# A change to a kernel

A Trainium2 kernel in raw Bass. Each change is traced through the code before it is run; then its result is given, and at the end why.

## The inputs

The reference program's inputs, by name, type and shape:

~~~text
x: float32 [6250, 256]
src: int32 [206250]
dst: int32 [206250]
edge_attr_16: float32 [206250, 16]
edge_attr_4: float32 [206250, 4]
edge_weight: float32 [206250]
L0_gnn_W_self: float32 [256, 256]
L0_gnn_W_neighbor: float32 [256, 256]
L0_gnn_bias: float32 [256]
L1_gnn_W_up0: float32 [64, 64]
L1_gnn_W_up1: float32 [64, 64]
L1_gnn_M1: float32 [16, 64]
L1_gnn_M2: float32 [64, 64]
L1_gnn_M3: float32 [64, 64]
L1_gnn_M4: float32 [64, 256]
L1_gnn_W_lin0: float32 [64, 64]
L1_gnn_W_lin1: float32 [64, 64]
L1_gnn_Wsc0: float32 [64, 64]
L1_gnn_Wsc1: float32 [64, 64]
L1_gnn_Wc0: float32 [64, 5]
L1_gnn_Wc1: float32 [64, 4]
L1_gnn_WB0: float32 [64, 64]
L1_gnn_WB1: float32 [64, 64]
L1_gnn_gamma0: float32 [64]
L1_gnn_beta0: float32 [64]
L1_gnn_gamma1: float32 [64]
~~~

## The kernel

This version passes the check below. Parts that the changes do not touch are left out, as marked.

~~~python
from contextlib import ExitStack
import concourse.bass as bass
from concourse import mybir
F32 = mybir.dt.float32
I32 = mybir.dt.int32
BF16 = mybir.dt.bfloat16
ALU = mybir.AluOpType
ACT = mybir.ActivationFunctionType
AX_X = mybir.AxisListType.X
ds = bass.ds
P = 128
N = 6250
E = 206250
D = 256
C = 64
R = 16
EPS = 1e-5
G = 4
SC = P * G
NU = -(-E // (2 * SC))
NSC = 2 * NU
EPAD = NU * 2 * SC
ETAIL = E - (NU - 1) * 2 * SC
ROUNDS = NU // 2
SROWS = NSC // 4
WU = 128
W = 32
GC = 32
GE = GC * P
DW = 7
WG = 136
HB = -(-N // P)
CW = HB * DW
U = 18
NPER = 9
VU = U + GE // (2 * SC)
OFF = NPER * GE // (2 * SC)
LEFT = NU - NPER * VU
R1 = (NPER * U + LEFT) // 2
DC = NPER * GC
DROWS = OFF // 2
TR = 125
NTR = N // TR
BUILDS = (2, 3, 2, 3, 2, 3, 2, 3, 2, 3, 2, 3, 2, 0, 0, 0, 0, 0)
STEPS = (2, 1, 2, 1, 2, 1, 2, 1, 2, 1, 2, 1, 1, 1, 0, 1, 0, 1)
# ... lines 46 to 50 left out
T = 50
# ... lines 52 to 56 left out
HN = H * P
NT = T - 1
PAIRS = (2, 4, 4, 4, 4, 4, 2, 1)
BN = 320
# ... lines 61 to 68 left out
HALF = -(-N // WU)
PASSES = (2 * HALF, -(-N // W))
def bc(ap, axis, n):
    ap = ap.unsqueeze(axis)
# ... lines 73 to 79 stand in the diff
    x2_tab = nc.dram_tensor("x2_tab", [NPAD, D], F32).ap()
# ... lines 81 to 105 stand in the diff
        return tab[ds(t * P, n * P), :].rearrange("(t p) d -> p t d", p=P)
    with ExitStack() as ctx:
        def sb(name, shape, dt=F32):
            return ctx.enter_context(nc.sbuf_tensor(name, shape, dt))
        def sem(name):
            return ctx.enter_context(nc.semaphore(name))
        acc = sb("acc", [P, 4, NPAD])
        work = sb("work", [P, T * D + 2560])
        mlp = sb("mlp", [P, 2560])
        ident = sb("ident", [P, P])
        ones = sb("ones", [P, P])
        win = sb("win", [P, W])
        ws_sb = sb("ws_sb", [P, 2, D])
        wn_sb = sb("wn_sb", [P, 2, D])
        bias_sb = sb("bias_sb", [P, D])
        edge_sb = sb("edge_sb", [P, 1664])
        m1_sb = sb("m1_sb", [P, 4, P])
        m2_sb = sb("m2_sb", [P, P])
        m3_sb = sb("m3_sb", [P, P])
# ... lines 125 to 148 left out
        ps = ctx.enter_context(nc.psum_tensor("ps", [P, 8, 512], F32))
        X = acc[:, 2:4, :].rearrange("p q n -> p (q n)").rearrange("p (t d) -> p t d", d=D)
        s_zx = sem("s_zx")
        s_zw = sem("s_zw")
# ... lines 153 to 159 stand in the diff
        s_sq = sem("s_sq")
        s_lnt = sem("s_lnt")
# ... lines 162 to 167 left out
        s_chk = sem("s_chk")
        s_chk_ps = sem("s_chk_ps")
# ... lines 170 to 183 stand in the diff
        wts2 = [(wn_sb[:, :, :], w_nb.rearrange("(k p) n -> p k n", p=P))]
        m4v = m4.rearrange("h (b c) -> h b c", b=4)
        for lo in range(2):
            r = slice(lo * C, (lo + 1) * C)
            wts += [(m2_sb[r, r], m2), (m3_sb[r, r], m3)]
# ... lines 189 to 208 left out
        with nc.Block() as block:
            @block.sync
            def _(sp):
# ... lines 212 to 221 left out
                full = (SROWS - 1) * 4 * SC
# ... lines 223 to 227 left out
                for i in (q, q + 1):
                    sp.dma_start(chk_i[SROWS - 1:SROWS, i, 0:r], dst[E - r:E].unsqueeze(0)).then_inc(s_chk_in, 16)
                    sp.dma_start(chk_i[SROWS - 1:SROWS, i, r:SC], dst[E - (SC - r):E].unsqueeze(0)).then_inc(s_chk_in, 16)
                with nc.allow_non_contiguous_dma(reason="one number in 512"):
                    sp.dma_start(base0_i[:, 0:NSC - 1], dst[0:(NSC - 2) * SC + 1:SC].unsqueeze(0)).then_inc(s_chk_in, 16)
                    sp.dma_start(cb_i, dst[0:(DC - 1) * P + 1:P].unsqueeze(0)).then_inc(s_chk_in, 16)
                sp.dma_start(base0_i[:, NSC - 1:NSC], dst[E0:E0 + 1].unsqueeze(0)).then_inc(s_chk_in, 16)
                for c in range(NCH):
# ... lines 236 to 253 stand in the diff
                nc.gpsimd.memset(ident[:, :], 0.0).then_inc(s_id, 1)
                nc.gpsimd.memset(ones[:, :], 1.0).then_inc(s_id, 1)
                pool.wait_ge(s_id, 3)
                nc.gpsimd.affine_select(out=ident[:, :], in_=ident[:, :], compare_op=ALU.not_equal, fill=1.0, base=0,
# ... lines 258 to 263 left out
                for to, of in wts2:
                    pool.dma_start(to, of).then_inc(s_wts2, 16)
                nc.gpsimd.memset(acc[:, 0:2, :], 0.0).then_inc(s_acc0, 1)
# ... lines 267 to 278 stand in the diff
                    nc.scalar.activation(rstd[:, t0:t0 + TC], lnt[:, 5, :], ACT.Sqrt, bias=eps_sb[:, 0:1],
                                         scale=1.0 / D).then_inc(s_sq, 1)
                    act.wait_ge(s_nb, c + 1)
                    with act.Fori(0, 2) as i:
                        for m in range(TC // 2):
                            t = i * (TC // 2) + (t0 + m)
                            nc.scalar.activation(row(h_st[:, ds(t, 1), :]), row(X[:, ds(t, 1), :]), ACT.Relu,
                                                 bias=nbias[:, ds(t, 1)], scale=rstd[:, ds(t, 1)]).then_inc(s_h, 1)
            @block.vector
            def _(dve):
                count = [0]
                def step(ins):
                    count[0] += 1
                    ins.then_inc(s_v0, 1)
# ... lines 293 to 301 stand in the diff
                    t0 = c * TC
                    dve.wait_ge(s_xin[c], 16 * (1 + (c == NCH - 1 and c * TC < T - 2)))
                    with dve.Fori(0, 2) as i:
                        for m in range(TC // 2):
                            t = i * (TC // 2) + (t0 + m)
                            nc.vector.bn_stats(row(mv[:, ds(t, 1), :]), row(X[:, ds(t, 1), :])).then_inc(s_bn, 1)
# ... lines 308 to 314 left out
                first, high, low, bad = (small[0:SROWS, 4 * k:4 * k + 4] for k in range(4))
# ... lines 316 to 402 left out
        def row_of(tab, u):
            return tab[ds(u, 1), :, :].rearrange("o p n -> (o p) n")
        def passes(eng, layer):
            return eng.value_load(npass[0:1, layer:layer + 1], min_val=1, max_val=PASSES[layer])
        s_turn = sem("s_turn")
        flat23 = acc[:, 2:4, :].rearrange("p q n -> p (q n)")
        tail = work[:, T * D:T * D + 2560]
        A = flat23[:, 0:HB * WG].rearrange("p (h w) -> p h w", w=WG)
# ... lines 411 to 417 stand in the diff
        x1o = mlp[:, 1792:2048]
        hot_u = tail[:, 0:2048].rearrange("p (s k w) -> p s k w", s=2, k=8)
        edge_i = tail[0:3 * GC, 2048:2176].bitcast(I32)
        edge_w = tail[0:3 * GC, 2048:2176]
        edge_d = tail[0:2 * GC, 2176:2304].bitcast(I32)
        edge_f = tail[0:3 * GC, 2304:2432]
        rel_d = tail[0:2 * GC, 2432:2560]
        hot_lo = edge_sb[:, 0:512].bitcast(BF16).rearrange("p (b w n) -> p b w n", b=2, w=4)
# ... lines 426 to 434 stand in the diff
        sums_ps = [ps[:, 6 + s, 0:2 * WU] for s in range(2)]
        tile_ps = ps[:, MISC, 0:D]
# ... lines 437 to 439 left out
        done_sems = []
        edge_scope = ctx.enter_context(ExitStack())
# ... lines 442 to 449 stand in the diff
        hot1 = [edge_sem(f"hot1_{s}") for s in range(2)]
        added1 = [edge_sem(f"added1_{s}") for s in range(2)]
        rel1 = edge_sem("rel1")
        base1 = edge_sem("base1")
# ... lines 454 to 464 stand in the diff
        chunk_hot, chunk_ps, chunk_added = edge_sem("chunk_hot"), edge_sem("chunk_ps"), edge_sem("chunk_added")
        a_read, a_zero, dense_done, dense_added = edge_sem("a_read"), edge_sem("a_zero"), edge_sem("dense_done"), edge_sem("dense_added")
        UP = U // 2
        NG = NPER + 1
        NH = DC + 1
        B_SUM = [sum(BUILDS[:i]) for i in range(U + 1)]
        V_SUM = [sum(STEPS[:i]) for i in range(U + 1)]
# ... lines 472 to 493 stand in the diff
                    sp.dma_start(ht_in[0:TR, :], h_tab[ds(t * TR, TR), :]).then_inc(tile_in, 16)
                def load_group(g, turn):
                    sp.wait_ge(group_f, turn)
                    for r in range(2):
                        sp.dma_start(edge_i[r * GC:(r + 1) * GC, :], edges_of(src, g)).then_inc(group_in, 16)
                    sp.dma_start(edge_w[2 * GC:3 * GC, :], edges_of(weight, g)).then_inc(group_in, 16)
                    sp.dma_start(edge_d[GC:2 * GC, :], edges_of(dst, g)).then_inc(group_in, 16)
                with sp.Fori(0, passes(sp, 0)) as pz:
# ... lines 502 to 512 stand in the diff
                                n = TILED.index(i) + 1
                                load_tile(k * len(TILED) + n, pz * NTR + k * len(TILED) + n)
# ... lines 515 to 523 stand in the diff
                        load_tile(t, pz * NTR + t)
                    sp.sem_inc(settled1, 1)
            @block.gpsimd
            def _(pool):
# ... lines 528 to 534 stand in the diff
                            for g in range(G):
# ... lines 536 to 548 stand in the diff
                    pool.wait_ge(settled1, pz * 4 + 4)
                    pool.sem_inc(s_turn, 1)
                    pool.dma_reset()
                    for s in range(2):
                        for j in range(2):
                            pool.sem_clear(got1[s][j])
                    pool.sem_inc(fresh1, 1)
            @block.scalar
            def _(act):
# ... lines 558 to 560 left out
                def pieces(k, c):
                    act.wait_ge(chunk_lo, pz * NH + k * GC + c + 1)
                    for w in range(3):
                        last = nc.scalar.activation(hot_lo[:, c % 2, w, :], hot_lo[:, c % 2, 3, :], ACT.Copy,
# ... lines 565 to 578 left out
                def third(b, turn, half):
                    act.wait_ge(r3_stored[b], half * 16)
                    act.wait_ge(z3_ready, turn + 1)
                    nc.scalar.activation(r3_1[:, b, :], ps[:, ZA, :], ACT.Silu).then_inc(r3_ready, 1)
                def store_tile(t, turn):
                    act.wait_ge(tile_x1, turn + 1)
                    act.dma_start(x1_tab[ds(t * TR, TR), :], x1o[0:TR, :]).then_inc(x1_stored, 16)
                zero(0, HB)
                with act.Fori(0, passes(act, 0)) as pz:
# ... lines 588 to 603 stand in the diff
                    def steps(k, m):
                        turn = pz * NU + k * VU + (m + 2)
                        first_two(turn, m % 2, turn - 2)
                    def rest(k, m):
                        turn = pz * NU + k * VU + m
                        half = pz * (NU // 2) + k * (VU // 2) + m // 2
# ... lines 610 to 648 left out
                        act.wait_ge(r3_stored[b], pz * (8 * NU) + 8 * NU)
                    act.wait_ge(x1_stored, pz * (16 * NTR) + 16 * NTR)
# ... lines 651 to 683 stand in the diff
                    if j == 0:
                        pe.wait_ge(hot1[s], use + 1)
                        pe.wait_ge(added1[s], use)
                    for g in range(G):
                        q = j * G + g
                        for half in range(2):
                            mm = nc.tensor.matmul(sums_ps[s][:, half * WU:(half + 1) * WU], rows_1[:, s, q, half * P:(half + 1) * P],
                                                  hot_u[:, s, q, :], start=(q == 0 and half == 0), stop=(q == 7 and half == 1))
                    mm.then_inc(summed1[s][j], 1)
                def chunk(k, c):
                    pe.wait_ge(chunk_hot, pz * NH + k * GC + (c + 1))
                    pe.wait_ge(chunk_added, (pz * NPER + k) * GC + c)
                    for w in range(3):
                        mm = nc.tensor.matmul(a_ps, hot_lo[:, c % 2, w, :], hot_col[:, c % 2, 0:CW], start=(w == 0), stop=(w == 2))
                    mm.then_inc(chunk_ps, 1)
                def dense(k, i):
# ... lines 700 to 702 left out
                    for h in range(H_SUM[i], H_SUM[i + 1]):
                        for half in range(2):
                            mm = nc.tensor.matmul(dense_ps[:, half, :], h_st[:, h, half * P:(half + 1) * P], A[:, h, :],
                                                  start=(h == 0 and half == 0), stop=(h == HB - 1 and half == 1))
                    mm.then_inc(a_read, 1)
                    if i == U - 1:
                        pe.sem_inc(dense_done, 1)
                def tile_a(turn):
                    pe.wait_ge(tile_in, turn * 32 + 32)
                    pe.wait_ge(tile_x1, turn)
                    for b in range(2):
                        mm = nc.tensor.transpose(tile_ps[:, b * P:b * P + TR], ht_in[0:TR, b * P:(b + 1) * P], ident[0:TR, 0:TR])
# ... lines 715 to 723 stand in the diff
                    nc.tensor.transpose(cols_ps, edge_f, ident[0:3 * GC, 0:3 * GC]).then_inc(group_tp, 1)
# ... lines 725 to 741 stand in the diff
                        for i in range(U):
                            use = pz * R1 + k * UP + i // 2
                            k9 = k * UP + i // 2
# ... lines 745 to 747 left out
                            for j in range(2):
                                m = V_SUM[i] + j
                                if j < STEPS[i]:
                                    step_a(k, m)
                                for _ in range(spot[2 * j]):
                                    chunk(k, c)
                                    c += 1
# ... lines 755 to 762 stand in the diff
                                    tile_a(tile)
                                if j == 0 and HIS[i]:
                                    dense(k, i)
                                if j == 0 and i == S_FROM + 2:
                                    pe.wait_ge(tile_x1, pz * NTR + k * len(TILED) + (len(TILED) + 1))
# ... lines 768 to 773 left out
                    for e in range(LEFT):
                        use, k9 = pz * R1 + (NPER * UP + e // 2), NPER * UP + e // 2
# ... lines 776 to 778 left out
                        elif e == 2:
                            pe.wait_ge(r2_ready, pz * NU + (NU - 1))
                            second(pz * NU + (NU - 1))
                        if e < 2:
                            step_b(NPER, e)
                        else:
                            pe.wait_ge(r3_ready, pz * NU + (NU - LEFT + e))
# ... lines 786 to 792 stand in the diff
                        tile_b(tile)
# ... lines 794 to 811 stand in the diff
                def add(u, use, i, order=None):
                    s = i % 2
                    b = dve.value_load(base_i[0:1, ds(u * 2, 1)], min_val=0, max_val=N - 1)
# ... lines 815 to 818 left out
                    to = acc[:, 0:2, ds(b, WU)]
# ... lines 820 to 826 left out
                def chunk_add(k, c):
# ... lines 828 to 833 left out
                    to = A[:, :, ds(o, DW)]
                    nc.vector.tensor_tensor(to, to, a_ps.rearrange("p (h w) -> p h w", w=DW), ALU.add).then_inc(chunk_added, 1)
                def dense_add(k):
                    b = dve.value_load(gb_i[0:1, ds(k, 1)], min_val=0, max_val=N - 1)
                    dve.wait_ge(dense_done, pz * NPER + k + 1)
# ... lines 839 to 848 stand in the diff
                    mid, n = slice(GC, 2 * GC), turn * 7
                    nc.vector.tensor_scalar(edge_i[0:GC, :], edge_i[0:GC, :], P - 1, None, ALU.bitwise_and).then_inc(group_step, 1)
# ... lines 851 to 879 left out
                def tile_ht_copy(turn):
                    dve.wait_ge(tile_tp, turn + 1)
# ... lines 882 to 890 stand in the diff
                    dve.wait_ge(base1, n)
# ... lines 892 to 896 left out
                with dve.Fori(0, passes(dve, 0)) as pz:
# ... lines 898 to 912 stand in the diff
                            u = start + (k * U + i)
# ... lines 914 to 916 left out
                            use_next = pz * R1 + k * UP + (i + 1) // 2
                            if i >= 1:
                                add(u - 1, pz * R1 + k * UP + (i - 1) // 2, i - 1, pz * NPER + k if i == 1 else None)
                            for j in range(2):
                                for b in range(2):
                                    for _ in range(spot[2 * j + b]):
                                        if c + 1 < GC:
                                            chunk_one(k, c + 1)
# ... lines 925 to 934 stand in the diff
                                    if i == S_FROM + 1:
                                        group_rows(pz * NG + k + 1)
                                    if i == S_FROM + 2:
                                        group_columns(pz * NG + k + 1)
# ... lines 939 to 946 stand in the diff
                        use = pz * R1 + (NPER * UP + e // 2)
                        u = NU - LEFT + e
                        tile = pz * NTR + (NTR - LEFT + e)
# ... lines 950 to 959 stand in the diff
                    dve.wait_ge(added1[1], pz * R1 + R1)
                    n = pz * 5 + 3
                    nc.vector.tensor_scalar(base_f[:, :], base_f[:, :], float(WU), None, ALU.add).then_inc(base1, 1)
# ... lines 963 to 969 left out
        def edge_syms(ph):
            return dict(
# ... lines 972 to 976 left out
                hot=[sem(f"hot{ph}_{s}") for s in range(2)],
# ... lines 978 to 983 left out
        def load_units(sp, S, edge_views, rads, edge_used):
            def load(u, pz, k, s):
                use = pz * ROUNDS + k
                for j in range(2):
                    sp.wait_ge(S["got"][s][j], k * (16 * G))
                sp.dma_start(idx[:, s, :].rearrange("p (j g) -> p j g", g=G), unit_of(src_u, u)).then_inc(S["idx"][s], 16)
                for used in edge_used:
                    sp.wait_ge(used[s], use)
                for to, view in edge_views:
                    sp.dma_start(to[:, s, :].rearrange("p (j g) -> p j g", j=2), unit_of(view, u)).then_inc(S["edge"][s], 16)
                sp.wait_ge(S["rad_used"][s], use)
                for to, of in rads(u, s):
                    sp.dma_start(to, of).then_inc(S["rad"][s], 16)
# ... lines 997 to 1005 left out
        def gather_units(pool, S, table, taken, waiters):
            with pool.Fori(0, passes(pool, 1)) as pz:
                with pool.Fori(0, ROUNDS) as k:
                    for s in range(2):
                        use = pz * ROUNDS + k
                        pool.wait_ge(S["idx"][s], use * 16 + 16)
                        for j in range(2):
                            pool.wait_ge(taken[s][j], use)
                            pool.sem_inc(s_turn, 1)
                            for g in range(G):
                                q = j * G + g
                                pool.indirect_dma_start(
                                    out=rows_g[:, s, q, :], out_offset=None, in_=table,
                                    in_offset=bass.IndirectOffsetOnAxis(ap=idx[:, s, q:q + 1], axis=0),
# ... lines 1020 to 1075 left out
        before = [sum(PAIRS[:c]) for c in range(CHUNKS + 1)]
# ... lines 1077 to 1422 left out
        with nc.Block() as block:
# ... lines 1424 to 1426 left out
                def load(i, m):
                    sp.dma_start(h2s[m], h2v[:, :, ds(i, 1), :].rearrange("p h o d -> p (h o) d")).then_inc(u_h2[m], 16)
# ... lines 1429 to 1532 left out
            def _(dve):
# ... lines 1534 to 1578 left out
                count = [1]
# ... lines 1580 to 1613 left out
                for i, group in enumerate(groups[4:], 4):
                    if not NCH <= i < NCH + POOL:
# ... lines 1616 to 1632 stand in the diff
        args[arg] = nc.dram_tensor("in_" + name, a.shape, mybir.dt.from_np(a.dtype), kind="ExternalInput").ap()
    args["out"] = nc.dram_tensor("out_0", (N, D), F32, kind="ExternalOutput").ap()
    build(nc, **args)
    r = run_bass_kernel_spmd(nc, [arrays], core_ids=[0])
    return r.results[0]["out_0"]
~~~

## The check

Each version is built for the chip and then run in the instruction-level simulator with its race detector on. The run must end, and the outputs must be finite and agree with the reference within bounds. A version can fail by a data race, a semaphore race, a deadlock, NaN or inf, wrong values, a read of memory that it has not written, or a refusal by the build. The simulator fills memory that was never written with NaN and refuses most reads of bytes that still belong to an earlier tile.

## Change 1, to the kernel above

~~~diff
--- before.py
+++ after.py
@@ -73,7 +73,7 @@
     shape = list(ap.shape)
     shape[axis] = n
     return ap.to_broadcast(shape)
-def build(nc, x, src, dst, attr16, attr4, weight, w_self, w_nb, bias, w_up0, w_up1, m1, m2, m3, m4,
+def build(nc, x, src, dst, attr16, attr4, weight, rec, w_self, w_nb, bias, w_up0, w_up1, m1, m2, m3, m4,
           w_lin0, w_lin1, w_sc0, w_sc1, wc0, wc1, w_b0, w_b1, gamma0, beta0, gamma1, out):
     h_tab = nc.dram_tensor("h_tab", [NPAD, D], F32).ap()
     up_tab = nc.dram_tensor("up_tab", [NPAD, D], F32).ap()
@@ -81,25 +81,14 @@
     h2t_tab = nc.dram_tensor("h2t_tab", [P, T * D], F32).ap()
     x1_tab = nc.dram_tensor("x1_tab", [NPAD, D], F32).ap()
     r_tab = nc.dram_tensor("r_tab", [NU, P, 4 * P], F32).ap()
-    src_tail = nc.dram_tensor("src_tail", [2 * SC], I32).ap()
-    dst_tail = nc.dram_tensor("dst_tail", [2 * SC], I32).ap()
-    w_tail = nc.dram_tensor("w_tail", [2 * SC], F32).ap()
-    a4_tail = nc.dram_tensor("a4_tail", [2 * SC, 4], F32).ap()
-    a16_tail = nc.dram_tensor("a16_tail", [2 * SC, R], F32).ap()
-    tails = ((src_tail, src), (dst_tail, dst), (w_tail, weight), (a4_tail, attr4), (a16_tail, attr16))
+    def units(full):
+        if len(full.shape) == 1:
+            return full.rearrange("(u j p g) -> u p j g", j=2, p=P, g=G)
+        return full.rearrange("(u j p g) f -> u p j (g f)", j=2, p=P, g=G)
     E0 = (NU - 1) * 2 * SC
-    def units(full, tail):
-        if len(full.shape) == 1:
-            return (full[0:E0].rearrange("(u j p g) -> u p j g", j=2, p=P, g=G),
-                    tail.rearrange("(j p g) -> p j g", j=2, p=P))
-        return (full[0:E0, :].rearrange("(u j p g) f -> u p j (g f)", j=2, p=P, g=G),
-                tail.rearrange("(j p g) f -> p j (g f)", j=2, p=P))
-    src_u, dst_u, w_u = units(src, src_tail), units(dst, dst_tail), units(weight, w_tail)
-    a4_u, a16_u = units(attr4, a4_tail), units(attr16, a16_tail)
+    src_u, dst_u, a4_u = units(src), units(dst), units(attr4)
     def unit_of(view, u):
-        if isinstance(u, int) and u == NU - 1:
-            return view[1]
-        return view[0][ds(u, 1), :, :, :].rearrange("o p j g -> (o p) j g")
+        return view[ds(u, 1), :, :, :].rearrange("o p j g -> (o p) j g")
     def row(ap):
         return ap.rearrange("p o n -> p (o n)")
     def rows(tab, t, n):
@@ -153,7 +142,6 @@
         s_xin = [sem(f"s_xin{c}") for c in range(NCH)]
         s_wts = sem("s_wts")
         s_wts2 = sem("s_wts2")
-        s_tail = sem("s_tail")
         s_chk_in = sem("s_chk_in")
         s_v0 = sem("s_v0")
         s_ln = sem("s_ln")
@@ -170,14 +158,12 @@
         h_st = work[:, 0:T * D].rearrange("p (t d) -> p t d", d=D)
         chk = mlp[0:SROWS, 0:4 * SC].rearrange("p (q e) -> p q e", q=4)
         chk_i = chk.bitcast(I32)
-        cst = work[:, T * D:T * D + 8 * R]
-        neg = work[:, T * D + 8 * R:T * D + 8 * R + 8].bitcast(I32)
         win_i = work[:, T * D + 256:T * D + 256 + CW].bitcast(I32)
         chk_c = mlp[0:DROWS, 0:4 * SC].rearrange("p (q e) -> p q e", q=4 * SC // P).bitcast(I32)
         cb_i = mlp[0:1, 2048:2048 + DC].bitcast(I32)
         cb_f, off_f = (work[0:1, T * D + 640 + k * DC:T * D + 640 + (k + 1) * DC] for k in range(2))
         zeros = acc[:, 0, 0:(NPAD - N) * D // P]
-        wts = [(ws_sb[:, :, :], w_self.rearrange("(k p) n -> p k n", p=P)), (bias_sb[0:1, :], bias.unsqueeze(0))]
+        wts = [(ws_sb[:, :, :], w_self.rearrange("(k p) n -> p k n", p=P)), (bias_sb[:, :], bias.unsqueeze(0).to_broadcast([P, D]))]
         for g in range(8):
             q, half = g // 2, g % 2
             wts.append((m1_sb[g * R:(g + 1) * R, q, half * C:(half + 1) * C], m1))
@@ -236,18 +222,10 @@
                     for t0 in (c * TC, c * TC + TC // 2):
                         sp.wait_ge(s_h, t0 + TC // 2)
                         sp.dma_start(rows(h_tab, t0, TC // 2), h_st[:, t0:t0 + TC // 2, :]).then_inc(s_hst, 16)
-                    if c == 0:
-                        sp.wait_ge(s_tail, 16 * len(tails))
-                        for tab, of in tails:
-                            if len(tab.shape) == 1:
-                                sp.dma_start(tab[0:ETAIL].unsqueeze(0), of[E0:E].unsqueeze(0)).then_inc(s_tail, 16)
-                            else:
-                                sp.dma_start(tab[0:ETAIL, :], of[E0:E, :]).then_inc(s_tail, 16)
                 sp.wait_ge(s_acc0, 1)
                 sp.dma_start(x1_tab[N:NPAD, :].rearrange("n d -> (n d)").rearrange("(p f) -> p f", p=P), zeros).then_inc(s_wts, 16)
                 sp.wait_ge(s_wts, 16 * len(wts) + 16)
                 sp.wait_ge(s_hst, 32 * NCH)
-                sp.wait_ge(s_tail, 32 * len(tails))
             @block.gpsimd
             def _(pool):
                 nc.gpsimd.iota(win_i, pattern=[[1, CW]], base=0, channel_multiplier=0).then_inc(s_id, 1)
@@ -267,12 +245,6 @@
                 pool.wait_ge(s_wts2, 16 * len(wts2))
             @block.scalar
             def _(act):
-                act.wait_ge(s_zw, 1)
-                for tab, of in tails:
-                    flat = tab if len(tab.shape) == 1 else tab.rearrange("e f -> (e f)")
-                    n = 1 if len(tab.shape) == 1 else tab.shape[1]
-                    fill = neg if tab is dst_tail else cst[:, 0:8].bitcast(I32) if tab is src_tail else cst[:, 0:8 * n]
-                    act.dma_start(flat.rearrange("(p f) -> p f", p=P), fill).then_inc(s_tail, 16)
                 for c in range(NCH):
                     t0 = c * TC
                     act.wait_ge(s_ln, c + 1)
@@ -293,9 +265,9 @@
                     dve.wait_ge(s_v0, count[0])
                 step(nc.vector.memset(X[:, T - 2:T, :], 0.0))
                 dve.sem_inc(s_zx, 1)
-                for to, value in ((m1_sb[:], 0.0), (m2_sb[:], 0.0), (m3_sb[:], 0.0), (bias_sb[:, :], 0.0), (cst, 0.0), (neg, -1)):
-                    nc.vector.memset(to, value).then_inc(s_v0, 1)
-                count[0] += 6
+                for to in (m1_sb[:], m2_sb[:], m3_sb[:]):
+                    nc.vector.memset(to, 0.0).then_inc(s_v0, 1)
+                count[0] += 3
                 step(nc.vector.memset(eps_sb[:, :], EPS))
                 dve.sem_inc(s_zw, 1)
                 for c in range(NCH):
@@ -411,7 +383,6 @@
         rows_1 = flat23[:, 6664:10760].rearrange("p (s k d) -> p s k d", s=2, k=8)
         r3_1 = flat23[:, 10760:11784].rearrange("p (s n) -> p s n", s=2)
         xt_in, ht_in, hT = (flat23[:, 11784 + k * D:11784 + (k + 1) * D] for k in range(3))
-        attr_t = flat23[:, 12552:12680]
         r1 = mlp[:, 0:512]
         r2 = mlp[:, 512:1536].rearrange("p (s n) -> p s n", s=2)
         attr = mlp[:, 1536:1792].rearrange("p (s n) -> p s n", s=2)
@@ -426,9 +397,8 @@
         hot_col = edge_sb[:, 512:856].bitcast(BF16).rearrange("p (b n) -> p b n", b=2)
         first_d = edge_sb[0:2 * GC, 856:857]
         rel_1 = edge_sb[:, 864:872]
-        idx_1 = edge_sb[:, 872:896].bitcast(I32).rearrange("p (s k) -> p s k", s=3)
-        dsti_1 = edge_sb[:, 896:912].bitcast(I32).rearrange("p (s k) -> p s k", s=2)
-        wgt = edge_sb[:, 912:928].rearrange("p (s k) -> p s k", s=2)
+        rec_1 = edge_sb[:, 1120:1192].rearrange("p (s k) -> p s k", s=3)
+        rec_i = rec_1.bitcast(I32)
         cols = edge_sb[:, 928:1088].rearrange("p (a c) -> p a c", a=5)
         w_bf = edge_sb[:, 1088:1120].bitcast(BF16).rearrange("p (a c) -> p a c", a=2)
         ZA, ZB, S2B, AB, MISC, IOTA = 0, 1, 2, 3, 4, 5
@@ -442,8 +412,7 @@
         def edge_sem(name):
             done_sems.append(edge_scope.enter_context(nc.semaphore(name)))
             return done_sems[-1]
-        idx_in = [edge_sem(f"idx_in{n}") for n in range(3)]
-        dst_in = [edge_sem(f"dst_in{s}") for s in range(2)]
+        rec_in = [edge_sem(f"rec_in{n}") for n in range(3)]
         got1 = [[edge_sem(f"got1_{s}{j}") for j in range(2)] for s in range(2)]
         chunk_lo = edge_sem("chunk_lo")
         summed1 = [[edge_sem(f"summed1_{s}{j}") for j in range(2)] for s in range(2)]
@@ -454,11 +423,11 @@
         settled1 = edge_sem("settled1")
         fresh1 = edge_sem("fresh1")
         attr_in = [edge_sem(f"attr_in{b}") for b in range(2)]
-        attr_tp, attr_copied, z1_ready, r1_ready, z2_ready, r2_ready, z3_ready, r3_ready = (
-            edge_sem(n) for n in ("attr_tp", "attr_copied", "z1_ready", "r1_ready", "z2_ready", "r2_ready", "z3_ready", "r3_ready"))
+        z1_ready, r1_ready, z2_ready, r2_ready, z3_ready, r3_ready = (
+            edge_sem(n) for n in ("z1_ready", "r1_ready", "z2_ready", "r2_ready", "z3_ready", "r3_ready"))
         r3_stored = [edge_sem(f"r3_stored{b}") for b in range(2)]
-        tile_in, tile_tp, tile_ht, tile_self, tile_x1, x1_stored = (
-            edge_sem(n) for n in ("tile_in", "tile_tp", "tile_ht", "tile_self", "tile_x1", "x1_stored"))
+        tile_in, tile_tp, tile_ht, tile_self, tile_xb, tile_x1, x1_stored = (
+            edge_sem(n) for n in ("tile_in", "tile_tp", "tile_ht", "tile_self", "tile_xb", "tile_x1", "x1_stored"))
         group_in, group_step, group_f, group_tp, group_cols = (
             edge_sem(n) for n in ("group_in", "group_step", "group_f", "group_tp", "group_cols"))
         column_step = edge_sem("column_step")
@@ -472,22 +441,20 @@
         H_SUM = [sum(HIS[:i]) for i in range(U + 1)]
         def edges_of(tab, g):
             return tab[ds(g * GE, GE)].rearrange("(c e) -> c e", e=P)
-        IDX_USES = [(2 * R1 - n + 2) // 3 for n in range(3)]
+        REC_USES = [(2 * R1 - n + 2) // 3 for n in range(3)]
         with nc.Block() as block:
             @block.sync
             def _(sp):
-                def load_idx(u, k9, i):
-                    for j in range(2):
-                        sp.wait_ge(got1[(i + 1) % 2][j], k9 * (16 * G))
-                    sp.dma_start(idx_1[:, i % 3, :].rearrange("p (j g) -> p j g", g=G), unit_of(src_u, u)).then_inc(idx_in[i % 3], 16)
-                def load(u, use, i):
-                    s = i % 2
-                    sp.wait_ge(hot1[s], use)
-                    sp.dma_start(dsti_1[:, s, :].rearrange("p (j g) -> p j g", g=G), unit_of(dst_u, u)).then_inc(dst_in[s], 16)
-                    sp.dma_start(wgt[:, s, :].rearrange("p (j g) -> p j g", g=G), unit_of(w_u, u)).then_inc(dst_in[s], 16)
+                def load_rec(u, k9, use, i):
+                    if i >= 3:
+                        sp.wait_ge(hot1[(i + 1) % 2], use)
+                        sp.sem_inc(s_turn, 1)
+                        for j in range(2):
+                            sp.wait_ge(got1[(i + 1) % 2][j], k9 * (16 * G))
+                    sp.dma_start(rec_i[:, i % 3, :], row_of(rec, u)).then_inc(rec_in[i % 3], 16)
                 def load_attr(w, b, turn):
-                    sp.wait_ge(attr_tp, turn - 1)
-                    sp.dma_start(attr[:, b, :].rearrange("p (j n) -> p j n", j=2), unit_of(a16_u, w)).then_inc(attr_in[b], 16)
+                    sp.wait_ge(z1_ready, turn - 1)
+                    sp.dma_start(attr[:, b, :], row_of(attr16, w)).then_inc(attr_in[b], 16)
                 def load_tile(t, turn):
                     sp.wait_ge(tile_x1, turn)
                     sp.dma_start(xt_in[0:TR, :], x[ds(t * TR, TR), :]).then_inc(tile_in, 16)
@@ -502,11 +469,12 @@
                     sp.wait_ge(fresh1, pz)
                     sp.sem_inc(s_turn, 1)
                     start = sp.value_load(start_i[0:1, 0:1], min_val=0, max_val=OFF)
-                    sp.dma_start(idx_1[:, 0, :].rearrange("p (j g) -> p j g", g=G), unit_of(src_u, start)).then_inc(idx_in[0], 16)
+                    for i in range(3):
+                        load_rec(start + i, 0, 0, i)
                     with sp.Fori(0, NPER) as k:
                         for i in range(U):
-                            load_idx(start + (k * U + (i + 1)), k * UP + i // 2, i + 1)
-                            load(start + (k * U + i), pz * R1 + k * UP + i // 2, i)
+                            done = k * UP + i // 2 + 1
+                            load_rec(start + (k * U + (i + 3)), done, pz * R1 + done, i + 3)
                             for m in range(V_SUM[i], V_SUM[i + 1]):
                                 load_attr(k * VU + (m + 3), (m + 3) % 2, pz * NU + k * VU + (m + 3))
                             if i in TILED:
@@ -515,9 +483,9 @@
                             if i == S_FROM:
                                 load_group(k + 1, pz * NG + k + 1)
                     for e in range(LEFT):
-                        if e + 1 < LEFT:
-                            load_idx(NU - LEFT + e + 1, NPER * UP + e // 2, e + 1)
-                        load(NU - LEFT + e, pz * R1 + (NPER * UP + e // 2), e)
+                        if e + 3 < LEFT:
+                            done = NPER * UP + e // 2 + 1
+                            load_rec(NU - LEFT + e + 3, done, pz * R1 + done, e + 3)
                         if e == 0:
                             load_attr(NU - 1, (NU - 1) % 2, pz * NU + (NU - 1))
                         t = NTR - LEFT + e
@@ -528,7 +496,7 @@
                 with pool.Fori(0, passes(pool, 0)) as pz:
                     def gather(use, n, i):
                         s = i % 2
-                        pool.wait_ge(idx_in[i % 3], n * 16 + 16)
+                        pool.wait_ge(rec_in[i % 3], n * 16 + 16)
                         for j in range(2):
                             pool.wait_ge(summed1[s][j], use)
                             pool.sem_inc(s_turn, 1)
@@ -536,13 +504,13 @@
                                 q = j * G + g
                                 pool.indirect_dma_start(
                                     out=rows_1[:, s, q, :], out_offset=None, in_=h_tab,
-                                    in_offset=bass.IndirectOffsetOnAxis(ap=idx_1[:, i % 3, q:q + 1], axis=0),
+                                    in_offset=bass.IndirectOffsetOnAxis(ap=rec_i[:, i % 3, q:q + 1], axis=0),
                                 ).then_inc(got1[s][j], 16)
                     with pool.Fori(0, R1 // 3) as k:
                         for i in range(6):
-                            gather(pz * R1 + k * 3 + i // 2, pz * IDX_USES[i % 3] + k * 2 + i // 3, i)
+                            gather(pz * R1 + k * 3 + i // 2, pz * REC_USES[i % 3] + k * 2 + i // 3, i)
                     for e in range(4):
-                        gather(pz * R1 + (R1 // 3 * 3 + e // 2), pz * IDX_USES[e % 3] + (R1 // 3 * 2 + e // 3), e)
+                        gather(pz * R1 + (R1 // 3 * 3 + e // 2), pz * REC_USES[e % 3] + (R1 // 3 * 2 + e // 3), e)
                     for s in range(2):
                         for j in range(2):
                             pool.wait_ge(got1[s][j], 16 * G * R1)
@@ -588,16 +556,15 @@
                     act.wait_ge(fresh1, pz)
                     act.sem_inc(s_turn, 1)
                     for w in range(2):
-                        act.dma_start(attr[:, w, :].rearrange("p (j n) -> p j n", j=2), unit_of(a16_u, w)).then_inc(attr_in[w], 16)
+                        act.dma_start(attr[:, w, :], row_of(attr16, w)).then_inc(attr_in[w], 16)
                     for r in range(2):
                         act.dma_start(edge_i[r * GC:(r + 1) * GC, :], src[0:GE].rearrange("(c e) -> c e", e=P)).then_inc(group_in, 16)
                     act.dma_start(edge_w[2 * GC:3 * GC, :], weight[0:GE].rearrange("(c e) -> c e", e=P)).then_inc(group_in, 16)
                     act.dma_start(edge_d[GC:2 * GC, :], dst[0:GE].rearrange("(c e) -> c e", e=P)).then_inc(group_in, 16)
                     act.dma_start(xt_in[0:TR, :], x[0:TR, :]).then_inc(tile_in, 16)
                     act.dma_start(ht_in[0:TR, :], h_tab[0:TR, :]).then_inc(tile_in, 16)
-                    act.wait_ge(attr_tp, pz * NU + 1)
-                    act.dma_start(attr[:, 0, :].rearrange("p (j n) -> p j n", j=2), unit_of(a16_u, 2)).then_inc(attr_in[0], 16)
                     act.wait_ge(z1_ready, pz * NU + 1)
+                    act.dma_start(attr[:, 0, :], row_of(attr16, 2)).then_inc(attr_in[0], 16)
                     nc.scalar.activation(r1, ps[:, ZA, :], ACT.Silu).then_inc(r1_ready, 1)
                     first_two(pz * NU + 1, 1, pz * NU)
                     store_tile(0, pz * NTR)
@@ -651,33 +618,27 @@
                     act.sem_inc(settled1, 1)
             @block.tensor
             def _(pe):
-                def turn_attr(b, turn, half):
+                def first(b, half, r3_before):
                     pe.wait_ge(attr_in[b], half * 16 + 16)
-                    nc.tensor.transpose(ps[:, ZB, 0:P], attr[:, b, :], ident[:, :]).then_inc(attr_tp, 1)
-                def first(turn, r3_before):
-                    pe.wait_ge(attr_copied, turn + 1)
                     pe.wait_ge(r3_ready, r3_before)
                     for q in range(4):
-                        mm = nc.tensor.matmul(ps[:, ZA, q * P:(q + 1) * P], m1_sb[:, q, :], attr_t, start=True, stop=True)
+                        mm = nc.tensor.matmul(ps[:, ZA, q * P:(q + 1) * P], m1_sb[:, q, :], attr[:, b, :], start=True, stop=True)
                     mm.then_inc(z1_ready, 1)
                 def second(turn):
                     pe.wait_ge(r1_ready, turn + 1)
+                    pe.wait_ge(r2_ready, turn)
                     nc.tensor.matmul(ps[:, ZB, :], m2_sb[:, :], r1, start=True, stop=True).then_inc(z2_ready, 1)
                 def third(b, turn):
                     pe.wait_ge(r2_ready, turn + 1)
                     nc.tensor.matmul(ps[:, ZA, :], m3_sb[:, :], r2[:, b, :], start=True, stop=True).then_inc(z3_ready, 1)
                 def step_a(k, m):
                     turn = pz * NU + k * VU + (m + 2)
-                    first(turn, turn - 2)
+                    first(m % 2, pz * (NU // 2) + k * (VU // 2) + (m + 2) // 2, turn - 2)
                     second(turn - 1)
                 def step_b(k, m):
                     turn = pz * NU + k * VU + (m + 2)
                     pe.wait_ge(r1_ready, turn + 1)
                     third(m % 2, turn - 2)
-                def step_c(k, m):
-                    turn = pz * NU + k * VU + (m + 2)
-                    pe.wait_ge(r2_ready, turn)
-                    turn_attr((m + 3) % 2, turn + 1, pz * (NU // 2) + k * (VU // 2) + (m + 3) // 2)
                 def sums(use, k9, i, j):
                     s = i % 2
                     pe.wait_ge(got1[s][j], k9 * (16 * G) + 16 * G)
@@ -715,9 +676,8 @@
                     mm.then_inc(tile_tp, 1)
                 def tile_b(turn):
                     pe.wait_ge(tile_ht, turn + 1)
-                    nc.tensor.matmul(tile_ps[0:TR, :], ones[:, 0:TR], bias_sb[:, :], start=True, stop=False)
                     for b in range(2):
-                        mm = nc.tensor.matmul(tile_ps[0:TR, :], hT[:, b * P:b * P + TR], ws_sb[:, b, :], start=False, stop=(b == 1))
+                        mm = nc.tensor.matmul(tile_ps[0:TR, :], hT[:, b * P:b * P + TR], ws_sb[:, b, :], start=(b == 0), stop=(b == 1))
                     mm.then_inc(tile_self, 1)
                 def group(turn):
                     pe.wait_ge(group_f, turn + 1)
@@ -725,17 +685,13 @@
                 with pe.Fori(0, passes(pe, 0)) as pz:
                     pe.wait_ge(fresh1, pz)
                     pe.sem_inc(s_turn, 1)
-                    turn_attr(0, pz * NU, pz * (NU // 2))
-                    first(pz * NU, pz * NU)
-                    turn_attr(1, pz * NU + 1, pz * (NU // 2))
+                    first(0, pz * (NU // 2), pz * NU)
                     group(pz * NG)
                     pe.wait_ge(r1_ready, pz * NU + 1)
-                    first(pz * NU + 1, pz * NU)
+                    first(1, pz * (NU // 2), pz * NU)
                     second(pz * NU)
                     pe.wait_ge(group_cols, pz * NG + 1)
                     tile_a(pz * NTR)
-                    pe.wait_ge(r2_ready, pz * NU + 1)
-                    turn_attr(0, pz * NU + 2, pz * (NU // 2) + 1)
                     pe.wait_ge(r1_ready, pz * NU + 2)
                     tile_b(pz * NTR)
                     with pe.Fori(0, NPER) as k:
@@ -755,8 +711,6 @@
                                 if j < STEPS[i]:
                                     step_b(k, m)
                                 sums(use, k9, i, j)
-                                if j < STEPS[i]:
-                                    step_c(k, m)
                                 if j == 0 and i in TILED:
                                     if TILED.index(i) == 0:
                                         pe.wait_ge(group_cols, pz * NG + k + 1)
@@ -786,7 +740,6 @@
                             third(e % 2, pz * NU + (NU - LEFT + e))
                         sums(use, k9, e, 0)
                         if e == 0:
-                            step_c(NPER, e)
                             pe.wait_ge(group_cols, pz * NG + NG)
                         tile_a(tile)
                         sums(use, k9, e, 1)
@@ -794,18 +747,18 @@
                     pe.sem_inc(settled1, 1)
             @block.vector
             def _(dve):
-                def hot(u, use, i, part):
-                    s = i % 2
+                def hot(u, use, n, i, part):
+                    s, r = i % 2, i % 3
                     if part == 0:
-                        dve.wait_ge(dst_in[s], use * 32 + 32)
+                        dve.wait_ge(rec_in[r], n * 16 + 16)
                         dve.wait_ge(hot1[1 - s], use + s)
                         base = bc(base_f[:, ds(u * 2, 1)], 2, G).to_broadcast([P, 2, G])
-                        nc.vector.tensor_tensor(rel_1.rearrange("p (j g) -> p j g", j=2), dsti_1[:, s, :].rearrange("p (j g) -> p j g", j=2),
+                        nc.vector.tensor_tensor(rel_1.rearrange("p (j g) -> p j g", j=2), rec_i[:, r, 8:16].rearrange("p (j g) -> p j g", j=2),
                                                 base, ALU.subtract).then_inc(rel1, 1)
                         dve.wait_ge(summed1[s][1], use)
                         dve.wait_ge(rel1, use * 2 + (s + 1))
                     for q in range(part * G, part * G + G):
-                        last = nc.vector.tensor_scalar(hot_u[:, s, q, :], ps[:, IOTA, 0:WU], rel_1[:, q:q + 1], wgt[:, s, q:q + 1],
+                        last = nc.vector.tensor_scalar(hot_u[:, s, q, :], ps[:, IOTA, 0:WU], rel_1[:, q:q + 1], rec_1[:, r, 16 + q:17 + q],
                                                        ALU.is_equal, ALU.mult)
                     if part == 1:
                         last.then_inc(hot1[s], 1)
@@ -839,10 +792,6 @@
                     dve.wait_ge(added1[1], pz * R1 + k * UP + UP)
                     to = acc[:, 0:2, ds(b, WG)]
                     nc.vector.tensor_tensor(to, to, dense_ps, ALU.add).then_inc(dense_added, 1)
-                def copy_attr(turn, z1):
-                    dve.wait_ge(attr_tp, turn + 1)
-                    dve.wait_ge(z1_ready, z1)
-                    nc.vector.tensor_copy(attr_t, ps[:, ZB, 0:P]).then_inc(attr_copied, 1)
                 def group_rows(turn):
                     dve.wait_ge(group_in, turn * 64 + 64)
                     dve.wait_ge(group_tp, turn)
@@ -882,9 +831,11 @@
                     dve.wait_ge(tile_self, turn)
                     nc.vector.tensor_copy(hT.rearrange("p (b n) -> p b n", b=2)[:, :, 0:TR],
                                           tile_ps.rearrange("p (b n) -> p b n", b=2)[:, :, 0:TR]).then_inc(tile_ht, 1)
+                    nc.vector.tensor_tensor(xt_in[0:TR, :], xt_in[0:TR, :], bias_sb[0:TR, :], ALU.add).then_inc(tile_xb, 1)
                 def tile_out(turn):
                     dve.wait_ge(tile_self, turn + 1)
                     dve.wait_ge(x1_stored, turn * 16)
+                    dve.wait_ge(tile_xb, turn + 1)
                     nc.vector.tensor_tensor(x1o[0:TR, :], xt_in[0:TR, :], tile_ps[0:TR, :], ALU.add).then_inc(tile_x1, 1)
                 def bases(n):
                     nc.vector.tensor_scalar(base_i[:, :], base_f[0:1, :], 0.0, float(N - 1), ALU.max, ALU.min).then_inc(base1, 1)
@@ -898,15 +849,12 @@
                     dve.wait_ge(fresh1, pz)
                     dve.sem_inc(s_turn, 1)
                     start = dve.value_load(start_i[0:1, 0:1], min_val=0, max_val=OFF)
-                    hot(start, pz * R1, 0, 0)
-                    hot(start, pz * R1, 0, 1)
-                    copy_attr(pz * NU, pz * NU)
+                    hot(start, pz * R1, pz * REC_USES[0], 0, 0)
+                    hot(start, pz * R1, pz * REC_USES[0], 0, 1)
                     group_rows(pz * NG)
-                    copy_attr(pz * NU + 1, pz * NU + 1)
                     group_columns(pz * NG)
                     tile_ht_copy(pz * NTR)
                     chunk_one(0, 0, fresh=True)
-                    copy_attr(pz * NU + 2, pz * NU + 2)
                     tile_out(pz * NTR)
                     with dve.Fori(0, NPER) as k:
                         for i in range(U):
@@ -925,10 +873,7 @@
                                         chunk_add(k, c)
                                         c += 1
                                     if b == 0 and i + 1 < U:
-                                        hot(u + 1, use_next, i + 1, j)
-                                    if b == 0 and j < STEPS[i]:
-                                        turn = pz * NU + k * VU + (V_SUM[i] + j + 2)
-                                        copy_attr(turn + 1, turn + 1)
+                                        hot(u + 1, use_next, pz * REC_USES[(i + 1) % 3] + k * (U // 3) + (i + 1) // 3, i + 1, j)
                                 if j == 0:
                                     if i in TILED:
                                         tile_ht_copy(tile)
@@ -939,8 +884,8 @@
                             if i in TILED:
                                 tile_out(tile)
                         chunk_one(k, GC)
-                        hot(start + (k * U + U), pz * R1 + k * UP + UP, 0, 0)
-                        hot(start + (k * U + U), pz * R1 + k * UP + UP, 0, 1)
+                        for j in range(2):
+                            hot(start + (k * U + U), pz * R1 + k * UP + UP, pz * REC_USES[0] + k * (U // 3) + U // 3, 0, j)
                         add(start + (k * U + (U - 1)), pz * R1 + k * UP + (UP - 1), U - 1)
                         dense_add(k)
                     for e in range(LEFT):
@@ -950,10 +895,9 @@
                         if e >= 1:
                             add(u - 1, pz * R1 + (NPER * UP + (e - 1) // 2), e - 1, pz * NPER + NPER if e == 1 else None)
                         if e + 1 < LEFT:
-                            hot(u + 1, pz * R1 + (NPER * UP + (e + 1) // 2), e + 1, 0)
-                            hot(u + 1, pz * R1 + (NPER * UP + (e + 1) // 2), e + 1, 1)
-                        if e == 0:
-                            copy_attr(pz * NU + (NU - 1), pz * NU + (NU - 1))
+                            for j in range(2):
+                                hot(u + 1, pz * R1 + (NPER * UP + (e + 1) // 2),
+                                    pz * REC_USES[(e + 1) % 3] + NPER * (U // 3) + (e + 1) // 3, e + 1, j)
                         tile_ht_copy(tile)
                         tile_out(tile)
                     add(NU - 1, pz * R1 + (R1 - 1), LEFT - 1)
@@ -1616,17 +1560,33 @@
                         add_parts(dve, nc.vector, [group], 1, u_fin1)
                     add_parts(dve, nc.vector, [group], 0, u_fin)
 _INS = (("x", "x"), ("src", "src"), ("dst", "dst"), ("attr16", "edge_attr_16"), ("attr4", "edge_attr_4"), ("weight", "edge_weight"),
+        ("rec", "edge_records"),
         ("w_self", "L0_gnn_W_self"), ("w_nb", "L0_gnn_W_neighbor"), ("bias", "L0_gnn_bias"), ("w_up0", "L1_gnn_W_up0"),
         ("w_up1", "L1_gnn_W_up1"), ("m1", "L1_gnn_M1"), ("m2", "L1_gnn_M2"), ("m3", "L1_gnn_M3"), ("m4", "L1_gnn_M4"),
         ("w_lin0", "L1_gnn_W_lin0"), ("w_lin1", "L1_gnn_W_lin1"), ("w_sc0", "L1_gnn_Wsc0"), ("w_sc1", "L1_gnn_Wsc1"),
         ("wc0", "L1_gnn_Wc0"), ("wc1", "L1_gnn_Wc1"), ("w_b0", "L1_gnn_WB0"), ("w_b1", "L1_gnn_WB1"),
         ("gamma0", "L1_gnn_gamma0"), ("beta0", "L1_gnn_beta0"), ("gamma1", "L1_gnn_gamma1"))
+def laid_out(inputs):
+    import numpy as np
+    def padded(name, value):
+        a = np.asarray(inputs[name])
+        return np.concatenate([a, np.full((EPAD - E,) + a.shape[1:], value, a.dtype)])
+    laid = dict(inputs)
+    src, dst, weight = padded("src", 0), padded("dst", -1), padded("edge_weight", 0.0)
+    laid["src"], laid["edge_attr_4"] = src, padded("edge_attr_4", 0.0)
+    laid["dst"], laid["edge_weight"] = dst, weight
+    three = np.stack([src.astype(np.int32), dst.astype(np.int32), weight.astype(np.float32).view(np.int32)])
+    laid["edge_records"] = three.reshape(3, NU, 2, P, G).transpose(1, 3, 0, 2, 4).reshape(NU, P, 24)
+    rbf = padded("edge_attr_16", 0.0).reshape(NU, 2, P, G, R)
+    laid["edge_attr_16"] = rbf.transpose(0, 1, 3, 4, 2).reshape(NU, P, P)
+    return laid
 def kernel(**inputs):
     import numpy as np
     import concourse.bacc as bacc
     from concourse.bass_utils import run_bass_kernel_spmd
     nc = bacc.Bacc("TRN2", target_bir_lowering=False, num_devices=1)
     arrays, args = {}, {}
+    inputs = laid_out(inputs)
     for arg, name in _INS:
         a = np.ascontiguousarray(inputs[name])
         arrays["in_" + name] = a
~~~

### Trace

1. Hunks in order.
   - `build` gains `rec`, the five `*_tail` tensors go, and `units` views padded arrays.
   - `s_tail`, `cst` and `neg` go. `bias_sb` is filled by a broadcast DMA.
   - SP and ACT tail DMAs go, with ACT's `act.wait_ge(s_zw, 1)`. Six memsets become three.
   - `attr_t`, `idx_1`, `dsti_1` and `wgt` go. `rec_1` takes `edge_sb[:, 1120:1192]`.
   - `idx_in`, `dst_in`, `attr_tp` and `attr_copied` go. `rec_in` and `tile_xb` arrive.
   - `load_rec` runs three units ahead. `load_attr` and ACT's third attr load wait on `z1_ready`.
   - PE loses `turn_attr`, `step_c` and the bias matmul. `second` gains an `r2_ready` wait.
   - DVE `hot` reads `rec_i`/`rec_1`, `copy_attr` goes, and a bias add joins `tile_ht_copy`.
   - The host gains `laid_out`.

2. Constants: NU=202, EPAD=206848, VU=22, OFF=36, LEFT=4, R1=83, and STEPS sums to 22. Padding adds 598 edges with src 0, dst -1 and weight 0, the same fills the tails had.

3. Record layout: `three.reshape(3, NU, 2, P, G).transpose(1, 3, 0, 2, 4)` gives per partition src at 0..7, dst at 8..15 and weight at 16..23, index j*4+g in each. Readers use `q:q+1`, `8:16` and `16+q:17+q` with q=j*G+g. The weight bits are stored as int32 and read through the fp32 view. These agree.

4. Attr layout: transposing (u,j,p,g,r) by (0,1,3,4,2) gives row j*64+g*16+r and column p. The old PE transpose of `(j g f)` columns gave exactly those rows, and `m1_sb` is loaded at rows g*R for g in 0..7. Each unit is 128 by 128. It matches.

5. Record slots: 166 units. `REC_USES` = 56, 55, 55, which sums to 166. Loads are 3 up front, 162 in the loop and 1 in the tail. U=18 is divisible by 3, so slot i%3 holds across k. DVE waits for n = 6k+(i+1)//3. At tail e=2, n=54+1=55, so the wait is 56*16 on slot 0, its 56th load. Pool's last gather, e=3, has n=54+1=55 too.

6. Is a slot overwritten while read? `load_rec(..., i+3)` waits `hot1[(i+4)%2]`, the parity of unit i, for `done = k*UP + i//2 + 1`. At k=0, i=0 that is hot1[0]>=1 and got1[0][j]>=64. At k=4, i=7 it is 40 uses of parity 1. At k=8, i=17 it is 81 on parity 1. Both consumers of the record, the DVE masks and the gather indices, are finished then. The next gather of that parity waits `summed1`, whose matmul waited for the full `got1`, so no later increment can meet this wait early. Only one load per `rec_in` slot is in flight.

7. Tail units: the loop loads `start+162..164` and the tail computes bases for 198..201. The computation of `start_i` is left out. The earlier code gathered src of `start+162` and used dst of `NU - LEFT` = 198 for the same unit, which are the same edges only with start=36. With 36 the loop's last loads are 198, 199 and 200, and the tail adds 201. All lie below NU.

8. Deadlock through deeper SP waits? At iteration i SP waits for hot(i), built in DVE iteration i-1, and got(i), whose gather needs sums of i-2. Neither needs anything SP issues later. `load_attr(m+3)` waits `z1_ready >= m+2`. With STEPS=2 the second load waits for turn m+2, made by `step_a(m)` at j=0, whose attr came one SP step before. PE's `step_a(m+1)` at j=1 then finds its data. `tile_a` stands after j=0 sums, so its load is reachable. At tail e=0, `load_rec` needs hot of unit 198, built at the end of k=8. The chain progresses.

9. Attr counts: turn t uses buffer t%2 and waits (t//2+1)*16. `first(m % 2, ... + k * (VU // 2) + (m + 2) // 2, ...)` gives t//2 since VU/2=11. At k=8, m=21, t=199 gives 99, and `load_attr` there fetches 200. The tail fetches 201. Reuse waits z1 of turn-2, which is the matmul that read that buffer. ACT's load of turn 2 waits z1_ready>=1, likewise.

10. Bank ZB: does the z2 matmul overrun ACT's read of the preceding z2? `second(turn)` now has `pe.wait_ge(r2_ready, turn)`. The old `step_c` waited for the same value earlier, so no new cycle forms. At e==2 the explicit wait of NU-1 equals the new one. For turn 0 it needs pz*NU, already held.

11. Bank ZA: `first(t)` follows `wait_ge(r1_ready, turn + 1)` of the preceding `step_b` and waits `r3_ready >= t-2`, so the r1 and r3 reads are over. The prologue keeps `wait_ge(r1_ready, pz * NU + 2)` before the loop. Losing `attr_copied` loses protection of `attr_t` and of `copy_attr`'s read of ZB, and neither exists any more.

12. Bias: `tile_ps` now starts at b=0 and accumulates at b=1. The Trainium skill's page "PSUM — Partial Sum Buffer" says a group's first matmul must clear the written bits, and b=0 does so. `xt_in += bias` runs after `tile_tp >= turn+1`, and PE issued those transposes after `tile_in` reached turn*32+32, so both DMAs had landed. `tile_out` waits `tile_xb`, and the next load waits `tile_x1`. Operands start at partition 0. The broadcast read is legal: "DMA: Bandwidth & Descriptors" in the Trainium skill allows a source to repeat, and the DMA writes all 128 rows of `bias_sb`, so the removed memset is not missed. `s_wts` is waited for before the block ends.

13. ACT's removed `s_zw` wait also covered `eps_sb`. Its Sqrt still waits `s_ln`. The `lnt` sums it reads are DVE's, and DVE had waited on `s_v0` for the eps memset before the statistics. The `s_ln` increment itself is left out. `count` is 1+3+1=5, equal to the increments.

14. Space: columns 1120..1191 lie after `w_bf` (to 1120) and within 1664. Lines 437 to 439 are left out, so another view there cannot be excluded. Remaining uses of `w_u` or `a16_u` in left-out lines cannot be seen; the printed second-layer code names `src_u` and passed views.

15. Other DRAM reads: `dst[E - r:E]` and `(NSC - 2) * SC` = 205824 stay inside real edges. `unit_of(view, NU-1)` reads the padded rows. `row_of` is defined before the edge block, and `rec` is in both `_INS` and the signature.

16. Forecast: no fault follows from the printed lines. The riskiest access is the slot rewrite three units ahead, closed by `sp.wait_ge(hot1[(i + 1) % 2], use)` with the `got1` waits. The next is ZB, closed by `pe.wait_ge(r2_ready, turn)`. A pass is expected, with residual risk in the left-out lines.

Verdict before the run: it passes the check (chance of passing: 84 in 100).

### Result

The version passed the check.

## Why change 1 passed

A near version failed with a data race:

~~~text
PsumBankConflict: PSUM bank conflict (core 0): PE WRITE(ps) and the earlier Activation READ(ps) both use PSUM bank 0, partitions 0-31, and nothing orders them: the earlier instruction is Activation instruction #67 and engine PE is only synchronized with Activation instructions through #66.
Prior Instruction I-2503 : ACT Activation wait:S[z2_ready]>=R[Activation_tmp_2494] out=[dt.float32@mlp_set:[[2560, 128], [1, 512]]] in=[dt.float32@ps_set:[[4096, 128], [1, 512]], 0, 1, 0] func=ActivationFunctionType.Silu  update:S[r1_ready]++1
[cut]
~~~

From that version to this one:

~~~diff
--- before.py
+++ after.py
@@ -448,7 +448,8 @@
                 def load_rec(u, k9, use, i):
                     if i >= 3:
+                        sp.wait_ge(hot1[(i + 1) % 2], use)
+                        sp.sem_inc(s_turn, 1)
                         for j in range(2):
                             sp.wait_ge(got1[(i + 1) % 2][j], k9 * (16 * G))
-                        sp.wait_ge(hot1[(i + 1) % 2], use)
                     sp.dma_start(rec_i[:, i % 3, :], row_of(rec, u)).then_inc(rec_in[i % 3], 16)
                 def load_attr(w, b, turn):
@@ -692,4 +693,5 @@
                     pe.wait_ge(group_cols, pz * NG + 1)
                     tile_a(pz * NTR)
+                    pe.wait_ge(r1_ready, pz * NU + 2)
                     tile_b(pz * NTR)
                     with pe.Fori(0, NPER) as k:
~~~

The easiest place to break is PSUM bank ZA, number 0, on entry to the PE loop. `step_a` with m=0 calls `first` for turn 2. It writes ZA after waiting only for `attr_in` and `r3_ready` at turn-2, which is the pass's starting value. ACT's Silu of turn 1 may still be reading ZA into `r1`. The wait inside `second(turn - 1)` comes after that write.

The line that closes it is `pe.wait_ge(r1_ready, pz * NU + 2)` before `tile_b(pz * NTR)`. The kernel before the change has it too. The near version lacks it, and its run stopped on PE writing bank 0 against an Activation Silu that reads `ps`, writes 512 columns of `mlp` and increments `r1_ready`. PE was synchronized through Activation #66, and the reader was #67. The PE instruction is not named; likely it is the turn 2 `first`. Later turns are covered by `step_b`, which waits for `r1_ready` at turn+1.

The rule, that PE's write must be ordered after another engine's read of the same bank, stands in the message and in the Trainium skill's page "PSUM — Partial Sum Buffer". The near diff's other hunk, which puts the `hot1` wait before the `got1` waits and adds `sp.sem_inc(s_turn, 1)`, is not tied to this message. What it prevents is not run separately.

The trace in hindsight. The forecast was right. Step 11 decided it: it named both the `step_b` wait and the prologue's `pe.wait_ge(r1_ready, pz * NU + 2)`, though step 16 ranked the record slots and ZB as riskier. The recounts hold: 598 padded edges, 166 record loads (3+162+1), slot uses 56, 55 and 55, waits of 40 and 81 in step 6, and 100 loads of attr buffer 1 by turn 199. Step 7 inferred start=36 because the computation of `start_i` is left out. Steps 13 and 14 also rested on left-out lines: the `s_ln` increment, possible views over `edge_sb`, and other users of the removed views. The pass settles these doubts for the checked input in the simulator only; a chip run is not run.

To carry over. When a change removes a pipeline stage and its waits, check the first loop trip separately: the first write to each reused PSUM bank must be ordered after the last prologue read by another engine, by the prologue where the loop's own wait comes only after that write.
